# A change to a kernel

A Trainium2 kernel in raw Bass. Each change is traced through the code before it is run; then its result is given, and at the end why.

## The inputs

The reference program's inputs, by name, type and shape:

~~~text
L0_attn_x: float32 [1, 2048, 128]
L0_attn_w_down_q: float32 [64, 128]
L0_attn_w_down_kv: float32 [64, 128]
L0_attn_w_up_q: float32 [1024, 64]
L0_attn_w_up_k: float32 [1024, 64]
L0_attn_w_up_v: float32 [1024, 64]
L0_attn_w_out: float32 [128, 1024]
L0_attn_ln_scale: float32 [128]
L0_attn_ln_bias: float32 [128]
L0_ffn_Wg: float32 [16, 128]
L0_ffn_W1: float32 [16, 128, 128]
L0_ffn_b1: float32 [16, 128]
L0_ffn_W2: float32 [16, 128, 128]
L0_ffn_b2: float32 [16, 128]
L0_ffn_W3: float32 [16, 128, 128]
L0_ffn_b3: float32 [16, 128]
L1_attn_W_dkv: float32 [128, 32]
L1_attn_W_uk: float32 [32, 512]
L1_attn_W_uv: float32 [32, 512]
L1_attn_W_dq: float32 [128, 64]
L1_attn_W_uq: float32 [64, 512]
L1_attn_W_qr: float32 [64, 256]
L1_attn_W_kr: float32 [128, 32]
L1_attn_W_out: float32 [512, 128]
L1_attn_idx_wq: float32 [128, 256]
L1_attn_idx_wk: float32 [128, 64]
L1_attn_idx_w: float32 [4]
L1_attn_raw_delta: float32 [16]
L1_ffn_t_emb: float32 [4, 128]
L1_ffn_sw1: float32 [128, 256]
L1_ffn_sb1: float32 [256]
L1_ffn_sw3: float32 [128, 256]
L1_ffn_sb3: float32 [256]
L1_ffn_sw2: float32 [256, 128]
L1_ffn_sb2: float32 [128]
L1_ffn_w1: float32 [8, 128, 128]
L1_ffn_b1: float32 [8, 128]
L1_ffn_w2: float32 [8, 128, 128]
L1_ffn_b2: float32 [8, 128]
~~~

## The kernel

This version passes the check below. Parts that the changes do not touch are left out, as marked.

~~~python
import math
from contextlib import ExitStack
import numpy as np
import concourse.bass as bass
from concourse import mybir
F32 = mybir.dt.float32
F16 = mybir.dt.float16
BF16 = mybir.dt.bfloat16
U16 = mybir.dt.uint16
U32 = mybir.dt.uint32
ALU = mybir.AluOpType
ACT = mybir.ActivationFunctionType
# ... lines 13 to 42 left out
class Order:
    def __init__(self, eng, sem):
        self.eng, self.sem, self.n = eng, sem, 0
    def mark(self, ins):
        ins.then_inc(self.sem, 1)
        self.n += 1
    def wait(self):
        self.eng.wait_ge(self.sem, self.n)
# ... lines 51 to 82 left out
def allocators(nc, ctx):
    return (lambda n, s, d: ctx.enter_context(nc.sbuf_tensor(n, s, d)),
            lambda n, s, d: ctx.enter_context(nc.psum_tensor(n, s, d)),
            lambda n: ctx.enter_context(nc.semaphore(n)))
# ... lines 87 to 89 left out
def latents(nc, dram, x, ident, keep):
    with ExitStack() as ctx:
        sb, ps, sem = allocators(nc, ctx)
# ... lines 93 to 104 left out
        x_in = [sem(f"x_in{c}") for c in range(NCH)]
        small_in, first_in, first_high = sem("small_in"), sem("first_in"), sem("first_high")
        var0, std0, own_sem = sem("var0"), sem("std0"), sem("dve_own0")
        scaled, xh_ready, hT_bank, hT_ready, lat_bank, hi_ready, lat_ready, ones, first_low = (
            sem(n) for n in ("scaled", "xh_ready", "hT_bank", "hT_ready", "lat_bank_full", "lat_hi_ready", "lat_ready",
# ... lines 110 to 257 left out
def heads(nc, dram, x, keep):
    with ExitStack() as ctx:
        sb, ps, sem = allocators(nc, ctx)
# ... lines 261 to 278 left out
        (aux_full, aux_free, rope_turned, hi_ready, lo_ready, shift_ready, scores_ready, probs_ready, low_ready,
         probs_used, inv_ready, norm_ready, v_own, weight_high, weight_ready, xa_full, x_ready) = (
            sem(n) for n in ("aux_full", "aux_free", "rope_turned", "hi_ready", "lo_ready", "shift_ready",
# ... lines 282 to 293 left out
        with nc.Block() as block:
# ... lines 295 to 377 left out
            def _(dve):
                def empty(kind, arg):
# ... lines 380 to 397 left out
                    elif kind == "v":
                        h, half = arg
                        if h >= 2:
                            dve.wait_ge(probs_used, (h - 1) * STEPS)
                        tiles = slice(8 * half, 8 * half + 8)
                        rows = bank.rearrange("p (t d) -> p t d", d=DH0)
                        dve.tensor_copy(v[h % 2][:, tiles, 0:DH0], rows).then_inc(v_own, 1)
                        dve.wait_ge(v_own, 2 * h + half + 1)
# ... lines 406 to 445 left out
            def _(pe):
                def fill(kind, arg):
# ... lines 448 to 460 left out
                    elif kind == "v":
                        h, half = arg
                        if h == 2 and half == 0:
                            pe.wait_ge(weight_ready, len(WEIGHTS))
                        for t in range(8):
                            tok = (8 * half + t) * P
# ... lines 467 to 546 left out
def layer0_attention(nc, dram, x, ident):
    with ExitStack() as ctx:
        sb, _, sem = allocators(nc, ctx)
# ... lines 550 to 564 left out
        for n in ("rope_in", "head_w_in", "w_in", "xa_ready"):
            keep[n] = sem(n)
# ... lines 567 to 585 left out
DOWN_LAG = 3
def layer0_experts(nc, dram, x, ident):
    with ExitStack() as ctx:
        sb, ps, sem = allocators(nc, ctx)
# ... lines 590 to 619 left out
        (small_in, var, std, own_sem, normed, xnT_full, xnT_ready, logits, gated, weT_full, weT_ready,
         bias_full, bias_added, chosen_ready, up_full, silu_ready, hid_ready, down_full, down_added, xn_hi_ready,
         xn_lo_ready, w_hi_ready, w_lo_ready, hi_ready, lo_ready) = (
            sem("e0_" + n) for n in (
# ... lines 624 to 627 left out
        w_in = [sem(f"e0_w_in{i}") for i in range(RING0)]
# ... lines 629 to 638 left out
        with nc.Block() as block:
# ... lines 640 to 793 left out
            def _(pe):
# ... lines 795 to 833 left out
                def expert(e, m, ahead):
                    pe.wait_ge(w_lo_ready, e + 1)
                    for c in range(NCH):
# ... lines 837 to 847 left out
                        if not known(n, DOWN_LAG):
                            before = (c - DOWN_LAG) % NCH
                            put_down(n - DOWN_LAG, before, m if c >= DOWN_LAG else (m - 1) % RING0)
# ... lines 851 to 854 left out
KW = CKV + ROPE1
# ... lines 856 to 874 left out
def projections1(nc, dram, x, ident, keep):
    with ExitStack() as ctx:
        sb, ps, sem = allocators(nc, ctx)
# ... lines 878 to 898 left out
        (w_in, turned, added, var, std, own_sem, normed, full, free, act_own, abs_ready, e_ready, u_ready, ln_ready,
         near_ready, hi_ready, low_free, mu_ready) = (sem("a1_" + n) for n in (
# ... lines 901 to 922 left out
        with nc.Block() as block:
# ... lines 924 to 980 left out
                    own.mark(dve.tensor_copy(near_key[:, :, ROPE1:], rows[:, :, 0:CKV]))
                    rotate(dve, own, near_key[:, :, 0:ROPE1], mu_k[:], cos_k[:], sin_k[:], soft(e, 0), soft(u, 0)
                           ).then_inc(near_ready, 1)
                for n, (kind, i) in enumerate(jobs):
                    src = bank[n % 4]
                    if kind == "ki":
                        cols = slice(i * CH, (i + 1) * CH)
                        dve.wait_ge(hi_ready, hi_no[kind, i])
                        dve.tensor_tensor(ki_lo[:, cols], src[0:DH1, :], ki_hi[0:DH1, cols], ALU.subtract
                                          ).then_inc(low_free, 1)
                    elif kind == "qi":
                        low = qi[DH1:, i // NCH, (i % NCH) * CH:(i % NCH + 1) * CH]
                        dve.wait_ge(hi_ready, hi_no[kind, i])
                        dve.tensor_tensor(low, src[DH1:, :], low, ALU.subtract).then_inc(low_free, 1)
                    elif kind == "q" and i % 2:
                        dve.wait_ge(full, n + 1)
                        dve.tensor_copy(QN[:, i, :, ROPE1:ROPE1 + CKV],
                                        src[:, 0:H1 * CKV].rearrange("p (h c) -> p h c", h=H1))
                        dve.tensor_copy(QN[:, i, :, 0:ROPE1], src[:, H1 * CKV:].rearrange("p (h r) -> p h r", h=H1)
                                        ).then_inc(low_free, 1)
                    for k in begin.get((kind, i), []):
                        dve.wait_ge(e_ready, k + 1)
                        own.link(dve.tensor_scalar(soft(u, k), soft(e, k), 1.0, None, ALU.add))
                        dve.scalar_tensor_tensor(soft(e, k), soft(u, k), -1.0, soft(e, k), ALU.add, ALU.subtract
                                                 ).then_inc(u_ready, 1)
                    for k in finish.get((kind, i), []):
                        dve.wait_ge(ln_ready, k + 1)
                        own.link(dve.tensor_tensor(soft(u, k), soft(u, k), soft(e, k), ALU.subtract))
                        dve.scalar_tensor_tensor(pre(k), pre(k), 0.0, soft(u, k), ALU.max, ALU.add
                                                 ).then_inc(mu_ready, 1)
                        if k == 0:
                            new_keys()
            @block.tensor
            def _(pe):
                def fill(n):
                    kind, i = jobs[n]
                    b = bank[n % 4]
                    before = jobs[n - 4] if n >= 4 else None
                    if before in free_no:
                        pe.wait_ge(free, free_no[before])
                    if before in low_no:
                        pe.wait_ge(low_free, low_no[before])
                    mm = lambda out, lhsT, rhs: pe.matmul(out, lhsT, rhs, start=True, stop=True)
                    cols = slice(i * CH, (i + 1) * CH)
                    if kind == "xnT":
                        for j in range(4):
                            ins = pe.transpose(b[:, j * P:(j + 1) * P], xn[:, 4 * i + j, :], ident[:])
                    elif kind == "kv":
                        for j in range(8):
                            t = 8 * i + j
                            ins = mm(b[:, j * KW:(j + 1) * KW], xnT[:, t * P:(t + 1) * P], wkvr[:])
                    elif kind == "cq":
                        ins = mm(b[0:CQ, :], wdq[:], xnT[:, cols])
                    elif kind == "wqq":
                        for h in range(H1):
                            ins = mm(b[0:CQ, h * CKV:(h + 1) * CKV], wuq[:, h, :], wuk[:, h, :])
                    elif kind == "q":
                        ins = mm(b[:], cqT[:, i * P:(i + 1) * P], wqq[:])
                    elif kind == "ki":
                        ins = mm(b[:], widxk[:], xnT[:, cols])
                    elif kind == "qi":
                        c = i % NCH
                        ins = mm(b[:], widxq[:, (i // NCH) * P:(i // NCH + 1) * P], xnT[:, c * CH:(c + 1) * CH])
                    elif kind == "nout":
                        for h in range(4):
                            ins = mm(b[0:CKV, h * D:(h + 1) * D], wuv[:, 4 * i + h, :], wo[:, 4 * i + h, :])
                    else:
                        for j in range(4):
                            ins = pe.transpose(b[0:KW, j * P:(j + 1) * P], near_key[:, 4 * i + j, :], ident[:])
                    ins.then_inc(full, 1)
                for n, (kind, i) in enumerate(jobs):
                    if n < NCH:
                        pe.wait_ge(normed, n + 1)
                    if n == NCH:
                        pe.wait_ge(w_in, len(loads) * 16)
                        pe.wait_ge(free, NCH)
                    if (kind, i) == ("q", 0):
                        pe.wait_ge(free, free_no["wqq", 0])
                    if (kind, i) == ("near", 0):
                        pe.wait_ge(near_ready, 2)
# ... lines 1061 to 1066 stand in the diff
EARLY_SLOTS = A_SLOT - 2
RANK_SLOTS = NT * NG + NG
RANK_OPS = 1 + 3 * (FAR // 8)
RANK_FIXED = 64
Q_SLOTS = (0, 3, 4, 7)
def index_schedule():
    slots = {}
    steps = []
    for n in range(NT + 1):
        idx = [("idx", n, i) for i in range(len(index_chunks(n)) * NIDX)] if n < NT else []
        rank = [("rank", n - 1, i) for i in range(RANK_OPS)] if n else []
        work = [w for i in range(len(idx) + len(rank)) for w in (idx[i:i + 1] + rank[i:i + 1])]
        if n < EARLY:
            for i, w in enumerate(work):
                slots.setdefault((n * len(work) + i) * EARLY_SLOTS // (EARLY * len(work)), []).append(w)
        else:
            steps += work
    cost = lambda w: (index_width(w[1]) if w[0] == "rank" else 0 if w[2] % NIDX == 0 else
                      min(CH, index_width(w[1]) - w[2] // NIDX * CH)) + RANK_FIXED
    total, done, shares = sum(map(cost, steps)), 0, RANK_SLOTS - EARLY_SLOTS
    slot, scored = 0, {}
    for w in steps:
        slot = max(slot, done * shares // total)
        if w[0] == "idx":
            scored[w[1]] = slot
        else:
            slot = max(slot, scored.get(w[1], -1) + 1)
        slots.setdefault(EARLY_SLOTS + slot, []).append(w)
        done += cost(w)
    return slots
def selected_schedule(slot, ranking):
    j = slot - A_SLOT
    group = lambda kind, j: [(kind, j // NG, j % NG)] if 0 <= j < NT * NG else []
    before = [w[1:] for w in ranking.get(slot - 1, []) if w[0] == "idx"]
    t, c, y = j // NG, (j + 1) // NG - 1, (j + 1) // NG - 2
    sums = {2: [("p", c, 0)], 3: [("p", c, 2), ("p", c, 4)], 4: [("ctx", c, 0)], 6: [("p", c, 1), ("p", c, 3)],
            7: [("p", c, 5), ("ctx", c, 1)]}
    work = [("relu", *w) for w in before]
    work += group("score", j - 1)
    work += [("q", 0, i) for i in range(4)] if j == 0 else []
    work += [("y", y, 0)] if (j + 1) % NG == 0 and 0 <= y < NT else []
    work += [("far", t, j % NG // 2)] if j % 2 == 0 and 0 <= t < NT else []
    work += group("max", j - 2) + group("exp", j - 3)
    work += [("q", t + 1, Q_SLOTS.index(j % NG))] if j % NG in Q_SLOTS and 0 <= t < NT - 1 else []
    work += group("den", j - 4) + group("norm", j - 5)
    work += sums.get((j + 1) % NG, []) if 0 <= c < NT else []
    work += [("sum", *w) for w in before]
    work += ranking.get(slot, [])
    work += [("spin", k, 0) for k in range(NT // SPIN)] if j == -2 else []
    ahead = j + 2
    work += [("keys", ahead // NG, ahead % NG // HALF)] if ahead % HALF == 0 and 0 <= ahead < NT * NG else []
    return work
def index_chunks(t):
    return [(lo, min(lo + CH, index_width(t))) for lo in range(0, index_width(t), CH)]
def selected_attention(nc, dram, x, ident, keep):
    with ExitStack() as ctx:
        sb, ps, sem = allocators(nc, ctx)
        rows, QN, near, nout, qi, ki_hi, ki_lo, mask = (
            keep[n] for n in ("rows", "queries", "near_keys", "nout", "qi", "ki_hi", "ki_lo", "mask"))
        index = [sb(f"index{i}", [P, T], F32) for i in range(2)]
        relu = [sb(f"relu{i}", [P, CH], F32) for i in range(1, NIDX)]
        top = sb("a1_top", [P, 8], F32)
        place = sb("place", [P, FAR], U32)
        placeT = [sb(f"placeT{i}", [P, FAR], U32) for i in range(PLACES)]
        far = [sb(f"far{i}", [P, 32, KW], F32) for i in range(RING)]
        turned = sb("far_turned", [P, 16, ROPE1], F32)
        swapped = sb("far_swapped", [P, 16, ROPE1], F32)
        angle = far[RING - 1][:].rearrange("p i k -> p (i k)").rearrange("p (a t r) -> p a t r", a=4, t=NT)
        qT = [sb(f"qT{i}", [2 * KW, 2, 32, 4, H1], F32) for i in range(2)]
        farT = sb("farT", [2 * KW, 2, 4, P], F32)
        probs = sb("a1_probs", [P, NG, SC], F32)
        probsT = sb("a1_probsT", [P, 3, NG, P], F32)
        biggest = sb("biggest", [P, NG], F32)
        den = sb("a1_den", [P, NG], F32)
        ctxT = sb("ctxT", [CKV, H1, P], F32)
        score = [ps(f"a1_score{i}", [P, CH], F32) for i in range(3)]
        turn = [ps(f"a1_turn{i}", [P, CH], F32) for i in range(2)]
        idx = [ps(f"a1_idx{i}", [P, CH], F32) for i in range(2)]
        ctxp = ps("a1_ctx", [CKV, CH], F32)
        (idx_full, relu_ready, summed, own_sem, place_ready, keys_ready, turn_full, turn_free, score_full, first_ready,
         shift_ready, exp_ready, den_ready, normed, ctx_full, ctx_copied) = (sem("a1_" + n) for n in (
             "idx_full", "relu_ready", "summed", "own2", "place_ready", "keys_ready", "turn_full", "turn_free",
             "score_full", "first_ready", "shift_ready", "exp_ready", "den_ready", "normed_p", "ctx_full", "ctx_copied"))
        far_in = [[sem(f"far_in{i}{half}") for half in range(2)] for i in range(RING)]
        mask_in, y_added, angles_in, queries_ready, q_copied = (sem(n) for n in (
            "mask_in", "y_added", "angles_in", "queries_ready", "q_copied"))
        sums_done = lambda n: n - (n + NIDX - 1) // NIDX
        ranking = index_schedule()
        schedule = [w for slot in range(A_SLOT + (NT + 1) * NG) for w in selected_schedule(slot, ranking)]
        TURNS = ("q", "far", "p", "y")
        order = [w for w in schedule if w[0] in TURNS]
        turn_no = {w: n + 1 for n, w in enumerate(order)}
        free_no = {w: n + 1 for n, w in enumerate(w for w in order if w[0] != "y")}
        idx_no = {w: n + 1 for n, w in enumerate(w for w in schedule if w[0] == "idx")}
        with nc.Block() as block:
            @block.sync
            def _(sp):
                for j, n in enumerate(("cos_q", "sin_q", "cos_near", "sin_near")):
                    sp.dma_start(angle[:, j], dram[n]).then_inc(angles_in, 16)
                for t in range(NT):
                    if t == 2:
                        sp.wait_ge(score_full, NG)
                        sp.dma_start(mask[:], dram["mask"]).then_inc(mask_in, 16)
                    sp.wait_ge(turn_free, free_no["q", t, 1])
                    sp.dma_start(qT[t % 2][KW:2 * KW, 1], qT[t % 2][0:KW, 1]).then_inc(q_copied, 16)
            @block.gpsimd
            def _(pool):
                pool.wait_ge(keep["table_out"], 16)
                for t in range(NT):
                    m = t % RING
                    pool.wait_ge(place_ready, t + 1)
                    if t == RING - 1:
                        pool.wait_ge(queries_ready, 2 * NT // SPIN)
# ... lines 1180 to 1185 stand in the diff
            @block.scalar
            def _(act):
                def empty_turn(kind, t, i):
                    n = turn_no[kind, t, i]
                    src = turn[n % 2]
                    act.wait_ge(turn_full, n)
                    if kind == "q":
                        if t >= 2:
                            act.wait_ge(score_full, (t - 1) * NG)
                        half = slice(4 * (i % 2), 4 * (i % 2) + 4)
                        ins = act.activation(qT[t % 2][0:KW, 1 - i // 2, :, :, half].rearrange("k i a h -> k h a i"),
                                             src[0:KW, :].rearrange("k (h a i) -> k h a i", h=4, a=4), ACT.Copy)
                    elif kind == "far":
                        if NPAIR * t + i >= 2:
                            act.wait_ge(score_full, 2 * (NPAIR * t + i - 1))
                        ins = act.activation(farT[:, i % 2, :, :], src[:].rearrange("k (i l) -> k i l", i=4), ACT.Copy)
                    elif kind == "p":
                        if t >= 1:
                            act.wait_ge(ctx_full, 2 * (t - 1) + i % 2 + 1)
                        ins = act.activation(probsT[:, i // 2, HALF * (i % 2):HALF * (i % 2) + HALF, :],
                                             src[:].rearrange("p (g l) -> p g l", g=HALF), ACT.Copy)
                    ins.then_inc(turn_free, 1)
                for kind, t, i in schedule:
                    if kind in TURNS and kind != "y":
                        empty_turn(kind, t, i)
                    elif kind == "relu":
                        n = idx_no["idx", t, i]
                        lo, hi = index_chunks(t)[i // NIDX]
                        act.wait_ge(idx_full, n)
                        h, values = i % NIDX, index[t % 2][:, lo:hi]
                        if h and n > NIDX:
                            act.wait_ge(summed, sums_done(n - NIDX))
                        elif h == 0 and t >= 2 and i == 0:
                            act.wait_ge(place_ready, t - 1)
                        act.activation(relu[h - 1][:, 0:hi - lo] if h else values, idx[n % 2][:, 0:hi - lo], ACT.Relu
                                       ).then_inc(relu_ready, 1)
                        if h == 0:
                            act.wait_ge(relu_ready, n)
                            act.activation(values, values, ACT.Copy, scale=keep["idx_w"][:, 0:1]
                                           ).then_inc(first_ready, 1)
                    elif kind == "exp":
                        n = t * NG + i
                        act.wait_ge(shift_ready, n + 1)
                        if t >= 1 and i % HALF == 0:
                            act.wait_ge(turn_full, turn_no["p", t - 1, 4 + i // HALF])
                        act.activation(probs[:, i, :], score[n % 3][:, 0:SC], ACT.Exp, bias=biggest[:, i:i + 1],
                                       accum_out=den[:, i:i + 1]).then_inc(exp_ready, 1)
                    elif kind == "norm":
                        row = probs[:, i, :]
                        act.wait_ge(den_ready, t * NG + i + 1)
                        act.activation(row, row, ACT.Copy, scale=den[:, i:i + 1]).then_inc(normed, 1)
                    elif kind == "ctx":
                        act.wait_ge(ctx_full, 2 * t + i + 1)
                        if t >= 1:
                            act.wait_ge(turn_full, turn_no["y", t - 1, 0])
                        half = ctxT[:].rearrange("c h (a i) -> c i a h", a=4)[:, 16 * i:16 * i + 16]
                        sums = ctxp[:].rearrange("c (i a h) -> c i a h", a=4, h=H1)
                        for a in range(4):
                            ins = act.activation(half[:, :, a], sums[:, :, a], ACT.Copy)
                        ins.then_inc(ctx_copied, 1)
            @block.vector
            def _(dve):
                own = Order(dve, own_sem)
                def rank(t, i):
                    w = index_width(t)
                    values = index[t % 2][:, 0:w]
                    r = 8 * ((i - 1) // 3)
                    if i == 0:
                        dve.wait_ge(summed, sums_done(idx_no["idx", t, len(index_chunks(t)) * NIDX - 1]))
                        cols, cap = (slice(0, w), keep["cap0"]) if t == 0 else (slice(w - P, w), keep["cap"])
                        own.mark(dve.tensor_tensor(values[:, cols], values[:, cols], cap[:], ALU.min))
                    elif i % 3 == 1:
                        own.wait()
                        own.mark(dve.max(top[:], values))
                    elif i % 3 == 2:
                        own.wait()
                        own.mark(dve.max_index(place[:, r:r + 8], top[:], values))
                    elif r + 8 < FAR:
                        own.wait()
                        own.mark(dve.match_replace(values, top[:], values, -3.4e38))
                    else:
                        own.wait()
                        if t >= PLACES:
                            before = t - PLACES
                            for half in far_in[before % RING]:
                                dve.wait_ge(half, (before // RING + 1) * 256)
                        dve.transpose(placeT[t % PLACES][:], place[:]).then_inc(place_ready, 1)
                for kind, t, i in schedule:
                    if kind == "rank":
                        rank(t, i)
                    elif kind == "sum":
                        n = idx_no["idx", t, i]
                        h = i % NIDX
                        lo, hi = index_chunks(t)[i // NIDX]
                        values = index[t % 2][:, lo:hi]
                        if h == 0:
                            continue
                        dve.wait_ge(relu_ready, n)
                        if h == 1:
                            dve.wait_ge(first_ready, (n - 1) // NIDX + 1)
                        else:
                            dve.wait_ge(summed, sums_done(n - 1))
                        dve.scalar_tensor_tensor(values, relu[h - 1][:, 0:hi - lo], keep["idx_w"][:, h:h + 1], values,
                                                 ALU.mult, ALU.add).then_inc(summed, 1)
                    elif kind == "keys":
                        m = t % RING
                        dve.wait_ge(far_in[m][i], (t // RING + 1) * 256)
                        every = lambda ap: ap[:].unsqueeze(1).broadcast_to([P, 16, ROPE1])
                        part = far[m][:, 16 * i:16 * i + 16, CKV:]
                        if t or i:
                            dve.wait_ge(keys_ready, 2 * t + i)
                        else:
                            dve.wait_ge(queries_ready, 2 * NT // SPIN)
                        rotate(dve, own, part, part, every(keep["cos_far"]), every(keep["sin_far"]), turned[:],
                               swapped[:]).then_inc(keys_ready, 1)
                    elif kind == "spin":
                        tiles = slice(SPIN * t, SPIN * t + SPIN)
                        dve.wait_ge(angles_in, 4 * 16)
                        mu_q = QN[:, tiles, :, 0:ROPE1]
                        buffers = [ap[:].rearrange("p (t h) r -> p t h r", t=SPIN) for ap in (turned, swapped)]
                        for i, first in enumerate((ROPE1 + CKV, 0)):
                            cos, sin = (angle[:, 2 * i + j, tiles].unsqueeze(2).broadcast_to([P, SPIN, H1, ROPE1])
                                        for j in range(2))
                            if t or i:
                                dve.wait_ge(queries_ready, 2 * t + i)
                            rotate(dve, own, QN[:, tiles, :, first:first + ROPE1], mu_q, cos, sin, *buffers
                                   ).then_inc(queries_ready, 1)
                    elif kind == "max":
                        n = t * NG + i
                        dve.wait_ge(score_full, n + 1)
                        if t >= 1:
                            dve.wait_ge(exp_ready, n - NG + 1)
                        dve.tensor_reduce(biggest[:, i:i + 1], score[n % 3][:, 0:SC], AX.X, ALU.max, negate=True
                                          ).then_inc(shift_ready, 1)
                    elif kind == "y":
                        n = turn_no[kind, t, i]
                        dve.wait_ge(turn_full, n)
                        dve.tensor_tensor(x[:, t, :], x[:, t, :], turn[n % 2][:, 0:P], ALU.add).then_inc(y_added, 1)
                    elif kind == "den":
                        dve.wait_ge(exp_ready, t * NG + i + 1)
                        dve.reciprocal(den[:, i:i + 1], den[:, i:i + 1]).then_inc(den_ready, 1)
            @block.tensor
            def _(pe):
                def fill_turn(kind, t, i):
                    n = turn_no[kind, t, i]
                    b = turn[n % 2]
                    before = order[n - 3] if n > 2 else None
                    if before and before[0] == "y":
                        pe.wait_ge(y_added, before[1] + 1)
                    elif before:
                        pe.wait_ge(turn_free, free_no[before])
                    if kind == "q" and i == 0:
                        pe.wait_ge(queries_ready, 2 * (t // SPIN) + 2)
                    if kind == "far" and i % 2 == 0:
                        pe.wait_ge(keys_ready, 2 * t + i // 2 + 1)
                    if kind == "p":
                        pe.wait_ge(normed, t * NG + HALF * (i % 2 + 1))
                    if kind == "y":
                        pe.wait_ge(ctx_copied, 2 * t + 2)
                    for j in range(4):
                        out = b[:, j * P:(j + 1) * P]
                        if kind == "q":
                            first = ROPE1 * (1 - i // 2)
                            ins = pe.transpose(out[0:KW, :], QN[:, t, 4 * (i % 2) + j, first:first + KW], ident[:])
                        elif kind == "far":
                            rows_2 = far[t % RING][:, 8 * i + 2 * j:8 * i + 2 * j + 2, :]
                            ins = pe.transpose(out, rows_2.rearrange("p i k -> p (i k)"), ident[:])
                        elif kind == "p":
                            g = HALF * (i % 2) + j
                            ins = pe.transpose(out, probs[:, g, (i // 2) * P:(i // 2 + 1) * P], ident[:])
                    if kind == "y":
                        for h in range(H1):
                            ins = pe.matmul(b[:, 0:P], ctxT[:, h, :], nout[:, h, :], start=(h == 0),
                                            stop=(h == H1 - 1))
                    ins.then_inc(turn_full, 1)
                def scores(t, g):
                    n = t * NG + g
                    b = score[n % 3]
                    pe.wait_ge(turn_free, max(free_no["q", t, 3], free_no["far", t, g // 2]))
                    if g == 0:
                        pe.wait_ge(q_copied, 16 * (t + 1))
                    if n >= 3:
                        pe.wait_ge(exp_ready, n - 2)
                    if t == 1 and g == 0:
                        pe.wait_ge(mask_in, 16)
                    pe.matmul(b[:, 0:SC], keep["unit"][:].bitcast(BF16), mask[:, g, :].bitcast(BF16), start=True,
                              stop=False, skip_group_check=True)
                    pe.matmul(b[:, 0:WIN], qT[t % 2][0:KW, 0, 4 * g:4 * g + 4].rearrange("k i a h -> k (i a h)"),
                              near[:, t * P:t * P + WIN], start=False, stop=False, skip_group_check=True)
                    for j in range(4):
                        i = 4 * g + j
                        half = slice(KW * (i % 2), KW * (i % 2) + KW)
                        queries, keys = qT[t % 2][half, 1, i], farT[half, g // 2 % 2, i % 8 // 2, :]
# ... lines 1379 to 1381 left out
                def sums(t, c):
# ... lines 1383 to 1391 left out
                    for i in range(16 * c, 16 * c + 16):
                        cols = slice((i % 4) * 32, (i % 4 + 1) * 32)
                        ins = pe.matmul(ctxp[:, (i % 16) * 32:(i % 16 + 1) * 32], far[t % RING][:, i, 0:CKV],
# ... lines 1395 to 1415 left out
def layer1_attention(nc, dram, x, ident):
    with ExitStack() as ctx:
        sb, _, sem = allocators(nc, ctx)
        keep = {
# ... lines 1420 to 1433 left out
            "rows_ready": sem("rows_ready"),
            "table_out": sem("table_out"),
# ... lines 1436 to 1445 left out
def layer1_experts(nc, dram, x, ident):
    with ExitStack() as ctx:
        sb, ps, sem = allocators(nc, ctx)
# ... lines 1449 to 1469 left out
        (w_in, var, std, own_sem, normed, xnT_full, xnT_ready, up_full, act_ready, hid_ready, hid_used,
         down_read, y_ready, y_turned, out_ready, out_done) = (
             sem("e1_" + n) for n in (
# ... lines 1473 to 1479 left out
        with nc.Block() as block:
# ... lines 1481 to 1538 left out
            def _(pe):
# ... lines 1540 to 1548 left out
                def rise(n):
                    if n >= 2:
                        pe.wait_ge(act_ready, n - 1)
                    if n < SHARED:
# ... lines 1553 to 1555 left out
                        cols, half = slice(c * CH, (c + 1) * CH), slice(k * P, (k + 1) * P)
                        pe.matmul(up[n % 2][:], sw1[:, half], xnT[:, cols], start=True, stop=True)
                        ins = pe.matmul(gate[n % 2][:], sw3[:, half], xnT[:, cols], start=True, stop=True)
# ... lines 1559 to 1692 left out
~~~

## The check

Each version is built for the chip and then run in the instruction-level simulator with its race detector on. The run must end, and the outputs must be finite and agree with the reference within bounds. A version can fail by a data race, a semaphore race, a deadlock, NaN or inf, wrong values, a read of memory that it has not written, or a refusal by the build. The simulator fills memory that was never written with NaN and refuses most reads of bytes that still belong to an earlier tile. The race detector takes semaphore waits and drains, with what follows from them, as order. Queue order serves between TensorE's matmuls and transposes, except in the row-tile case below; on another engine it does not order a compute instruction's write after an earlier compute instruction's read, whatever the distance. It also counts as data races, when nothing orders them, two engines on one PSUM bank and 32-partition quadrant, reads included; two matmuls from different row tiles of one tiling mode into one bank and quadrant; and two Pool instructions in which different Q7 cores both read or both write the same 16 partitions, the cores being counted from each operand's start partition. A wait on an engine's compute instruction covers its earlier compute instructions. Most reads of SBUF or PSUM bytes last written under another tensor's name are refused, padding included.

## Change 1, to the kernel above

~~~diff
--- before.py
+++ after.py
@@ -1061,6 +1061,7 @@
                     fill(n)
 RING = 3
 NPAIR = NG // 2
+IN_FLIGHT = 2
 PLACES = 6
 A_SLOT = 24
 EARLY = 3
@@ -1180,6 +1181,9 @@
                     if t >= RING:
                         pool.wait_ge(ctx_full, 2 * (t - RING + 1))
                     for i in range(32):
+                        if i >= IN_FLIGHT:
+                            landed = i - IN_FLIGHT
+                            pool.wait_ge(far_in[m][landed // 16], t // RING * 256 + 16 * (landed % 16 + 1))
                         pool.indirect_dma_start(far[m][:, i, :], None, keep["table"],
                                                 bass.IndirectOffsetOnAxis(ap=placeT[t % PLACES][:, i:i + 1], axis=0)
                                                 ).then_inc(far_in[m][i // 16], 16)
~~~

### Trace

1. The diff, hunk by hunk. Hunk 1 adds the module constant `IN_FLIGHT = 2` beside `RING = 3` and `PLACES = 6`; it touches no buffer. Hunk 2 adds, in the Pool loop over `i in range(32)`, a wait on `far_in[m][landed // 16]` before each gather from `i = 2` on. The gathers, their destinations `far[m][:, i, :]`, their offsets in `placeT[t % PLACES]` and their increments are unaltered. No tile, bank or operand is new.

2. Name and index check. `IN_FLIGHT` stands at module level, so the block sees it. `landed` runs from 0 to 29, so `landed // 16` is 0 or 1, which fits the two semaphores made by `for half in range(2)`. `m = t % RING` is 0 to 2. The wait names a semaphore and an integer, and Pool already waits in the same manner with `pool.wait_ge(place_ready, t + 1)`. Nothing here is illegal.

3. Base value. Each half of one tile makes 16 gathers, each with `.then_inc(far_in[m][i // 16], 16)`, hence 256 per half. Slot `m` serves tiles m, m+3, m+6, so before tile t the semaphore should stand at `t // RING * 256`: t = 0 gives 0, t = 3 gives 256, t = 7 gives 512. The last gather waited on in half 0 is `landed = 15`, with threshold base + 256, and the DVE uses the same total in `dve.wait_ge(far_in[m][i], (t // RING + 1) * 256)`. The counting agrees.

4. Can Pool stall on itself? At `i = 2` it asks for base + 16, with gathers 0 and 1 already issued, worth 32. At `i = 17` it asks for base + 256 on half 0, where all 16 gathers have been issued. At `i = 18` it asks for base + 16 on half 1, where gathers 16 and 17 have been issued. At `i = 31`, `landed = 29` asks for base + 224, and gathers 16 to 30 supply 240. Every threshold can be reached from gathers already queued, which depend on no later Pool instruction. The slower issue only delays `far_in`; the outer waits `place_ready` and `ctx_full` are as before. This place does not hang.

5. Do several increments meet one wait? At t = 0, i = 2 the instruction is `pool.wait_ge(far_in[0][0], 16)`. Gathers 0 and 1 were issued with no wait between them, both on Pool, and both carry an increment of 16 on `far_in[0][0]`. The intended meaning is that gather 0 has landed. The Trainium skill's DMA page states that each of the 16 SDMA engines posts its own +1, that the engines finish independently, and that two DMAs in flight on one semaphore can let the wait for the first pass on increments of the second.

6. By numbers: 15 increments from gather 0 and 1 from gather 1 make 16; so do 8 and 8. Even if each gather's 16 is taken as one lump, gather 1's lump alone brings the value to 16. Queue position on Pool does not settle it, since the same page says that two DMAs through the same engine are not ordered in completion. No line between the two gathers orders gather 1's increment after the wait or after gather 0's.

7. A middle trip. At i = 9, threshold 128 is meant to cover gather 7. Gather 8 is already issued on the same half, so its increments can fill the count again. At i = 16, threshold 240 faces gathers 14 and 15, which is the same ambiguity. At i = 17 it closes: 256 is the whole of half 0, and gather 16 counts on the other semaphore. At i = 18 it opens again on half 1 with gathers 16 and 17.

8. Does the ambiguity damage data? Gathers write disjoint `far[m][:, i, :]`, and readers of `far` still wait for the full 256. `dve.transpose(placeT[t % PLACES][:], place[:])` likewise waits for `(before // RING + 1) * 256` on both halves. No consumer relies on a partial value, so values and data order stay as they were.

9. Earlier waits on these semaphores asked only for whole multiples of 256, with every contributing gather needed; tile t + 3 starts after `ctx_full`. The partial thresholds are what the change introduces.

10. Weighing. Space, legality, stalling and data all hold. The forecast is a semaphore race, met at the first tile at i = 2, where gather 0's or gather 1's increments can satisfy the wait for 16 on `far_in[0][0]`. This depends on the structure of the code, not on a lucky schedule. What remains uncertain is whether the detector treats gathers of one Pool queue as completing in order.

Verdict before the run: it fails with a semaphore race (chance of passing: 10 in 100).

### Result

The version failed with a semaphore race.

~~~text
SemaphoreRace: Pool (I-34157) waits for semaphore $205 far_in00 >= 16, which can be met by Pool (I-34151) (incremented it to 16) and also by Pool (I-34154) (incremented it to 32): on hardware the wait may pass after either.
~~~

## Trying a fix

Steps 5 and 6 found this: $205 `far_in00 >= 16` is the added Pool wait at `i = 2`, and I-34151 and I-34154 are gathers 0 and 1. A repair can give the two gathers in flight different semaphores; indexing by `i % IN_FLIGHT` does so without new ones.

~~~diff
--- before.py
+++ after.py
@@ -1184,8 +1184,9 @@
                         if i >= IN_FLIGHT:
                             landed = i - IN_FLIGHT
-                            pool.wait_ge(far_in[m][landed // 16], t // RING * 256 + 16 * (landed % 16 + 1))
+                            pool.wait_ge(far_in[m][landed % IN_FLIGHT],
+                                         t // RING * 256 + 16 * (landed // IN_FLIGHT + 1))
                         pool.indirect_dma_start(far[m][:, i, :], None, keep["table"],
                                                 bass.IndirectOffsetOnAxis(ap=placeT[t % PLACES][:, i:i + 1], axis=0)
-                                                ).then_inc(far_in[m][i // 16], 16)
+                                                 ).then_inc(far_in[m][i % IN_FLIGHT], 16)
             @block.scalar
             def _(act):
@@ -1294,5 +1295,6 @@
                     elif kind == "keys":
                         m = t % RING
-                        dve.wait_ge(far_in[m][i], (t // RING + 1) * 256)
+                        for lane in far_in[m]:
+                            dve.wait_ge(lane, t // RING * 256 + 128 * (i + 1))
                         every = lambda ap: ap[:].unsqueeze(1).broadcast_to([P, 16, ROPE1])
                         part = far[m][:, 16 * i:16 * i + 16, CKV:]
~~~

Each semaphore now has one gather in flight within a tile, since gather i follows the wait for gather i - 2. Each still gains 256 per tile, so the wait before `dve.transpose` holds. The risk is the keys wait for base + 128: gathers 16 and 17 add to the same semaphores, but only after Pool's waits for gathers 14 and 15, hence after every counted increment. A left-out wait by halves would break; none is likely. Chance of passing: 90 in 100.

The patched version passed the check.

The run confirms that one semaphore per gather in flight cures the race, and that the lowered `keys` thresholds pass with it; the patched version was not run on a chip. The change's cap is kept, and no order beyond it is added within a tile. As in change 1, gathers 30 and 31 have no Pool wait before the next tile's first two, so the cap holds only within a tile. That no left-out wait goes by halves was a guess.

## Why change 1 failed

The rule has two parts. The Trainium skill's DMA page says that two DMAs in flight on one semaphore can fill each other's count. For a wait for at least a count, a DMA's uncounted increment is safe only if it is ordered after the wait or after the counted increments. Before the change, the printed `far_in` waits needed all 16 gathers of a half.

On a chip. The wait can pass early, as the page says, but it guards no data: gathers write disjoint `far[m][:, i, :]`, and the printed `keys` and `transpose` waits still need 256. Only the cap on gathers in flight would be loose, and the kernel passed with no cap. Chip behaviour: not run.

The trace in hindsight. The forecast was right, and steps 5 and 6 decided it. The numbers of steps 3, 4 and 7 recount correctly: 240 supplied against 224 at i = 31, the race open at i = 9 and i = 16, closed at i = 17 by 256. The result settles the doubt left in step 10 for this wait: the detector does not take the increments of gathers 0 and 1 on `far_in00` as ordered. Step 8's claim about readers of `far` rests partly on the left-out lines of `sums`.

To carry over. When a change adds a wait for part of a semaphore's count to throttle DMAs, check whether a later DMA already in flight adds to the same semaphore; if so, the wait is unambiguous only if its threshold needs every increment issued so far, or if the later increments are ordered after the wait or after those that it counts.
